# A change to a kernel

A Trainium2 kernel in raw Bass. Each change is traced through the code before it is run; then its result is given, and at the end why.

## The inputs

From the reference program:

~~~python
kernel_name = 'mk_macaron_d1_jaxref_r8_ad4abf'
_drawn_inputs = setup_inputs
def setup_inputs(seed: int=0):
    np.random.seed(seed)
    _w = jnp.asarray
    def _L0_attn_setup():
        import jax, jax.numpy as jnp
        import numpy as np
        B, N, D = (4, 512, 128)
        EPS = 1e-05
        key = jax.random.key(seed)
        kx, kq, kk, kv, ka, kg, ko = jax.random.split(key, 7)
        s = D ** (-0.5)
        return {'x': jax.random.normal(kx, (B, N, D), dtype=jnp.float32), 'gamma': jnp.ones((D,), dtype=jnp.float32), 'wq': jax.random.normal(kq, (D, D), dtype=jnp.float32) * s, 'wk': jax.random.normal(kk, (D, D), dtype=jnp.float32) * s, 'wv': jax.random.normal(kv, (D, D), dtype=jnp.float32) * s, 'wa': jax.random.normal(ka, (D, 2 * D), dtype=jnp.float32) * s, 'wg': jax.random.normal(kg, (D, D), dtype=jnp.float32) * s, 'wo': jax.random.normal(ko, (D, D), dtype=jnp.float32) * s}
    _L0_attn_in = _L0_attn_setup()
    def _L0_ffn_setup():
        import jax, jax.numpy as jnp
        import numpy as np
        B, S, D, E, H = (2, 128, 128, 16, 256)
        TOP_K = 2
        TEMP = 1.0
        key = jax.random.key(seed)
        ks = jax.random.split(key, 4)
        sc_d = 1.0 / np.sqrt(D)
        sc_h = 1.0 / np.sqrt(H)
        return {'x': jax.random.normal(ks[0], (B, S, D), dtype=jnp.float32), 'Wr': jax.random.normal(ks[1], (D, E), dtype=jnp.float32) * sc_d, 'br': jnp.zeros((E,), dtype=jnp.float32), 'W1': jax.random.normal(ks[2], (E, D, H), dtype=jnp.float32) * sc_d, 'b1': jnp.zeros((E, H), dtype=jnp.float32), 'W2': jax.random.normal(ks[3], (E, H, D), dtype=jnp.float32) * sc_h, 'b2': jnp.zeros((E, D), dtype=jnp.float32)}
    _L0_ffn_in = _L0_ffn_setup()
    _d = {'L0_attn_x': _L0_attn_in['x'], 'L0_attn_gamma': _L0_attn_in['gamma'], 'L0_attn_wq': _L0_attn_in['wq'], 'L0_attn_wk': _L0_attn_in['wk'], 'L0_attn_wv': _L0_attn_in['wv'], 'L0_attn_wa': _L0_attn_in['wa'], 'L0_attn_wg': _L0_attn_in['wg'], 'L0_attn_wo': _L0_attn_in['wo'], 'L0_ffn_Wr': _L0_ffn_in['Wr'], 'L0_ffn_br': _L0_ffn_in['br'], 'L0_ffn_W1': _L0_ffn_in['W1'], 'L0_ffn_b1': _L0_ffn_in['b1'], 'L0_ffn_W2': _L0_ffn_in['W2'], 'L0_ffn_b2': _L0_ffn_in['b2']}
    _x0 = _d['L0_attn_x']
    _d['L0_attn_x'] = jax.random.normal(jax.random.fold_in(jax.random.key(seed), 1), (32, 256, 128), dtype=_x0.dtype)
    del _x0
    return _d
def setup_inputs(seed=0):
    import zlib
    import numpy as np
    out = dict(_drawn_inputs(seed))
    spreads = {'L0_attn_gamma': (1.0, 0.2),
     'L0_ffn_br': (0.0, 0.1),
     'L0_ffn_b1': (0.0, 0.1),
     'L0_ffn_b2': (0.0, 0.1)}
    factors = {}
    for name, (base, spread) in spreads.items():
        noise = np.random.default_rng([zlib.crc32(name.encode()), seed]).standard_normal(out[name].shape)
        drawn = base * np.exp(spread * noise) if base else spread * noise
        out[name] = jnp.asarray(drawn.astype(out[name].dtype))
    for name, factor in factors.items():
        out[name] = (out[name] * factor).astype(out[name].dtype)
    return out
~~~

## The kernel

This version passes the check below. Parts that the changes do not touch are left out, as marked.

~~~python
import concourse.bass as bass
from concourse import mybir
from contextlib import ExitStack
P = 128
D = 128
B, N = 32, 256
E, H = 16, 256
G = 4
T = B * N // G // P
C = N // T
BG = B // G
NT = 2 * T + E
NP = NT // 2
SLOTS = 4
XBUF = 3
EPS = 1e-5
TINY = 1e-18
ORDER = [("N", (0, 0), None), ("R", 0, 0), ("K", 0, 0, 0), ("W", 0, 0), ("N", (0, 1), None), ("R", 0, 1), ("K", 0, 1, 0),
         ("W", 0, 1), ("N", (0, 2), None), ("N", (0, 3), None), ("E", 0, 0, 0, 0, 24), ("R", 0, 2), ("G", 0, 0, 0, 4),
         ("K", 0, 2, 0), ("W", 0, 2), ("R", 0, 3), ("E", 0, 1, 0, 0, 12), ("C", 0, 0, 0, 4), ("S", 0), ("N", None, 0),
         ("T", 0), ("A0", 0), ("K", 0, 3, 0), ("A", 0), ("I", 0), ("W", 0, 3), ("A1", 0), ("G", 0, 1, 0, 4),
         ("E", 0, 1, 0, 12, 24), ("E", 0, 2, 0, 0, 12), ("A2", 0), ("A3", 0), ("C", 0, 1, 0, 4), ("S", 1),
         ("E", 0, 2, 0, 12, 24), ("N", (1, 0), 1), ("R", 1, 0), ("T", 1), ("A0", 1), ("G", 0, 2, 0, 4), ("K", 1, 0, 0),
         ("A", 1), ("C", 0, 2, 0, 3), ("I", 1), ("W", 1, 0), ("A1", 1), ("E", 0, 3, 0, 0, 24),
         ("A2", 1), ("C", 0, 2, 3, 4), ("S", 2), ("A3", 1), ("G", 0, 3, 0, 2),
         ("E", 1, 0, 0, 0, 4), ("N", (1, 1), 2), ("R", 1, 1), ("T", 2), ("A0", 2), ("G", 0, 3, 2, 4), ("K", 1, 1, 0),
         ("A", 2), ("C", 0, 3, 0, 4), ("I", 2), ("W", 1, 1), ("A1", 2), ("E", 1, 0, 0, 4, 24), ("E", 1, 1, 0, 0, 4),
         ("A2", 2), ("S", 3), ("A3", 2), ("G", 1, 0, 0, 4),
         ("E", 1, 1, 0, 4, 8), ("N", (1, 2), 3), ("R", 1, 2), ("T", 3), ("A0", 3), ("K", 1, 2, 0),
         ("A", 3), ("C", 1, 0, 0, 4), ("I", 3), ("W", 1, 2), ("A1", 3), ("E", 1, 1, 0, 8, 24), ("E", 1, 2, 0, 0, 8),
         ("A2", 3), ("A3", 3),
         ("E", 1, 2, 0, 8, 12), ("N", (1, 3), None), ("R", 1, 3), ("G", 1, 1, 0, 4), ("K", 1, 3, 0), ("W", 1, 3),
         ("C", 1, 1, 0, 4), ("E", 1, 2, 0, 12, 24), ("E", 1, 3, 0, 0, 24), ("G", 1, 2, 0, 4), ("C", 1, 2, 0, 4),
         ("G", 1, 3, 0, 4), ("C", 1, 3, 0, 4)]
HALVED = ()
SLOT = {(f, g, 0): g for f in range(2) for g in range(G)}
SLOT.update({fg + (1,): G + i for i, fg in enumerate(HALVED)})
TILES = {(f, g, h): T // 2 if (f, g) in HALVED else T for f, g, h in SLOT}
def build(nc, x, gamma, wq, wk, wv, wa, wg, wo, wr, br, w1, b1, w2, b2, out):
    f32, bf16, i32, u32 = mybir.dt.float32, mybir.dt.bfloat16, mybir.dt.int32, mybir.dt.uint32
    ALU = mybir.AluOpType
    ACT = mybir.ActivationFunctionType
    AX = mybir.AxisListType
    ds = bass.ds
    add, sub, mult = ALU.add, ALU.subtract, ALU.mult
    x_v = x.rearrange("(g b) (c l) d -> g (b c) l d", g=G, l=T)
    out_v = out.rearrange("(g b) (c l) d -> g (b c) l d", g=G, l=T)
    slots = len(set(SLOT.values()))
    rows_in = [nc.dram_tensor(f"rows_in{i}", (NT * P, D), f32, kind="Internal").ap() for i in range(slots)]
    rows_out = [nc.dram_tensor(f"rows_out{i}", (NT * P, D), f32, kind="Internal").ap() for i in range(slots)]
    up_weights = nc.dram_tensor("up_weights", (E, D, H + 2), f32, kind="Internal").ap()
    bias2_parts = nc.dram_tensor("bias2_parts", (3, E, D), bf16, kind="Internal").ap()
    kind_no = {}
# ... lines 54 to 57 left out
    gathers = []
    seen, last, pairs = {}, None, 0
    for st in ORDER:
        if st[0] == "E":
            pairs_at[st] = pairs
            pairs += st[5] - st[4]
            pairs_by[st[1:4]] = pairs
        if st[0] == "G" and st[1:3] not in gathers:
            gathers.append(st[1:3])
        ranks_by[st] = seen.get("K", 0)
        kind_no[st] = seen.get(st[0], 0)
        seen[st[0]] = kind_no[st] + 1
        psum_before[st] = last
        if st[0] in ("R", "T", "A", "E", "A3"):
            last = st
    def rows_put(f, g, half):
        rn = kind_no[("R", f, g)]
        return 16 * 2 * (T * (rn // XBUF) + (half + 1) * TILES[f, g, half])
    with ExitStack() as ctx:
        def sb(name, shape, dt):
            return ctx.enter_context(nc.sbuf_tensor(name, shape, dt))
        def sem(name):
            return ctx.enter_context(nc.semaphore(name))
        X = sb("X", [P, G, T, D], f32)
        XL = sb("XL", [P, XBUF, T, D], f32)
        WUP = sb("WUP", [P, SLOTS, 2, H + 2], f32)
        W2 = sb("W2", [P, E * H], f32)
        B2R = sb("B2R", [3, E * D], bf16)
        WA = sb("WA", [P, 6, D], f32)
        WO = sb("WO", [P, D], f32)
        WR = sb("WR", [P, E], f32)
        BR = sb("BR", [P, E], f32)
        GM = sb("GM", [P, 1], f32)
        GS = sb("GS", [P, 1], f32)
        ident = sb("ident", [P, P], f32)
        onesf = sb("onesf", [P, P], f32)
        before = sb("before", [P, P], bf16)
        ones = sb("ones", [P, P], bf16)
        iota_i = sb("iota_i", [P, NT], i32)
        iota_f = sb("iota_f", [P, NT], f32)
        keep = sb("keep", [P, E, T + 1], f32)
        IDX = sb("IDX", [P, G, T, 2], u32)
        WGT = sb("WGT", [P, G, 2, T], f32)
# ... lines 101 to 110 left out
        XT = sb("XT", [P, T * D], f32)
        LG = sb("LG", [P, T, E], f32)
        MX = sb("MX", [P, T, 8], f32)
        IX = sb("IX", [P, T, 8], u32)
        IXF = sb("IXF", [P, T, 2], f32)
# ... lines 116 to 125 left out
        rowf = sb("rowf", [P, T, 2], f32)
        tef = sb("tef", [1, NT], f32)
        tep = sb("tep", [1, NP], f32)
        xs = sb("xs", [P, 2, 4, D], f32)
        xsT = sb("xsT", [P, 2, 2 * P], f32)
        hidT = sb("hidT", [P, 2, 4 * P], f32)
        eo = sb("eo", [P, 2, 4, D], f32)
        got = sb("got", [P, T, 2, D], f32)
        kv = sb("kv", [P, T * P], f32)
        cr = sb("cr", [P, T, P], f32)
        ci = sb("ci", [P, T, P], f32)
        qg = sb("qg", [P, T * P], f32)
        S = sb("S", [P, 4 * T * P], f32)
        scratch = sb("scratch", [P, 1024], f32)
        W = T * P
        tmp = [S[:, i * W:(i + 1) * W] for i in range(4)]
        XN = kv[:].rearrange("p (l d) -> p l d", l=T)
        def spans(buf, rows, count):
            return buf.rearrange("p (f j c) -> p f j c", f=rows, j=count)
        span2, span4 = spans(S[:, 0:2 * W], 4, T // 2), spans(S[:, 2 * W:3 * W], 4, T // 4)
        span8, span16 = spans(scratch[:], 4, T // 8), spans(XT[:, 0:4 * P], 4, 1)
        before2 = spans(S[:, 3 * W:4 * W], 2, T // 2)
        Y = XT[:, 0:4 * P].rearrange("p (f b c) -> p f b c", f=4, b=BG)
        zeros = kv[:]
        b2f = S[0:E, 0:D]
        b2p = S[0:E, 1024:2048].bitcast(bf16)[:, 0:3 * D].rearrange("e (k h) -> e k h", k=3)
        hot = scratch[:, 0:512].rearrange("p (k t e) -> p k t e", k=2, t=T)
        sel = scratch[:, 512:1024].rearrange("p (k t e) -> p k t e", k=2, t=T)
        tcmp = scratch[0:1, 0:NT * E].rearrange("p (t e) -> p t e", t=NT)
        ps = [ctx.enter_context(nc.psum_tensor(f"bank{i}", [P, 512], f32)) for i in range(8)]
        x_in = [sem(f"x_in{g}") for g in range(G)]
        zeroed = [sem(f"zeroed{i}") for i in range(slots)]
        w_in, down_in, up_put = sem("w_in"), sem("down_in"), sem("up_put")
        bias_in, parts_out, bias_rows = sem("bias_in"), sem("parts_out"), sem("bias_rows")
        consts, zero_ready, parts_ready = sem("consts"), sem("zero_ready"), sem("parts_ready")
        dve_chain, pool_chain = sem("dve_chain"), sem("pool_chain")
        rank_read, x_added, gs_ready = sem("rank_read"), sem("x_added"), sem("gs_ready")
        xl_ready, xt_ps, xt_sb, logits_ps = sem("xl_ready"), sem("xt_ps"), sem("xt_sb"), sem("logits_ps")
        gap_ready, gap_exp, mask_ready, rank_ps, rows_ready = (sem("gap_ready"), sem("gap_exp"), sem("mask_ready"),
                                                             sem("rank_ps"), sem("rows_ready"))
        scattered = [sem(f"scattered{i}") for i in range(XBUF)]
        logits_read = sem("logits_read")
        norm_ready, xn_ready_act = sem("norm_ready"), sem("xn_ready_act")
        qg_ready = sem("qg_ready")
        xs_in = [sem(f"xs_in{i}") for i in range(2)]
        eo_out = [sem(f"eo_out{i}") for i in range(2)]
        up_in = [sem(f"up_in{i}") for i in range(SLOTS)]
        xsT_ps, xsT_sb, hid_ps, hid_sb = sem("xsT_ps"), sem("xsT_sb"), sem("hid_ps"), sem("hid_sb")
        eo_ps, eo_sb = sem("eo_ps"), sem("eo_sb")
        got_in = [sem(f"got_in{i}") for i in range(4)]
        combined = sem("combined")
        xn_ready, xnT_ps, xnT_sb = sem("xn_ready"), sem("xnT_ps"), sem("xnT_sb")
        proj_ps, proj_act, proj_dve = sem("proj_ps"), sem("proj_act"), sem("proj_dve")
        r2_ready, r_ready, log_ready, inv_ready = sem("r2_ready"), sem("r_ready"), sem("log_ready"), sem("inv_ready")
        m_ready = sem("m_ready")
        y_ready, wo_ps, stored = sem("y_ready"), sem("wo_ps"), sem("stored")
        block = ctx.enter_context(nc.Block())
        small_weights, down_weights, up_parts = 9 * 16, 2 * 16, 3 * 16
        @block.sync
        def _(sp):
# ... lines 186 to 200 left out
            sp.wait_ge(zero_ready, 1)
            def clear(slot):
                for i in range(NT // T):
                    sp.dma_start(rows_in[slot][i * P * T:(i + 1) * P * T, :].rearrange("(p t) d -> p (t d)", p=P),
                                 zeros).then_inc(zeroed[slot], 16)
            for g in range(G):
                clear(g)
# ... lines 208 to 212 left out
                                     w2.rearrange("e (c h) o -> c h e o", c=2)[c]).then_inc(down_in, 16)
                    sp.wait_ge(parts_ready, 1)
                    sp.dma_start(bias2_parts.rearrange("k e h -> e k h"), b2p).then_inc(parts_out, 16)
                    sp.wait_ge(parts_out, 16)
                    sp.dma_start(B2R[:], bias2_parts.rearrange("k e h -> k (e h)")).then_inc(bias_rows, 16)
                if g + 2 < G:
                    sp.dma_start(X[:, g + 2, :, :], x_v[g + 2]).then_inc(x_in[g + 2], 16)
            sp.wait_ge(up_put, up_parts)
            def experts(at, f, g, half, lo, hi):
                rn, slot = kind_no[("R", f, g)], SLOT[f, g, half]
                def load_rows(d, old=True):
                    if old:
                        sp.wait_ge(xsT_ps, at - 2 + d * 2)
                def load_weights(d, v, old=True):
                    words = sp.value_load(TE4[0:1, slot, ds(d + lo // 2, 1)], min_val=0, max_val=E ** 4 - 1)
                    for h in range(2):
                        u = 2 * v + h
                        if old:
                            sp.wait_ge(hid_sb, at + (h - 3) + d * 2)
                        for a in range(2):
                            e = (words // E ** (2 * h + a)) % E if 2 * h + a < 3 else words // E ** 3
                            sp.dma_start(WUP[:, u, a, :],
                                         up_weights[ds(e, 1), :, :].rearrange("o d h -> (o d) h")).then_inc(up_in[u], 16)
                def rows(d, v):
                    sp.dma_start(xs[:, v, :, :],
                                 rows_in[slot][ds((d + lo // 2) * 4 * P, 4 * P), :].rearrange("(q p) d -> p q d", p=P)).then_inc(xs_in[v], 16)
                sp.wait_ge(rows_ready, kind_no[("K", f, g, half)] + 1)
                load_weights(0, 0, at > 0)
                sp.wait_ge(scattered[rn % XBUF], rows_put(f, g, half))
                for d in range(2):
                    load_rows(d, at > 0)
                    rows(d, d)
                load_weights(1, 1, at > 0)
                if hi - lo > SLOTS:
                    with sp.Fori(1, (hi - lo) // SLOTS) as q:
                        for v in range(2):
                            load_rows(q * 2 + v)
                            rows(q * 2 + v, v)
                            load_weights(q * 2 + v, v)
            waiting = []
            for st in ORDER:
                if st[0] == "E":
                    experts(pairs_at[st], *st[1:])
                    for cn, g in waiting:
                        sp.wait_ge(combined, 4 * (cn + 1))
                        sp.dma_start(out_v[g], X[:, g, :, :]).then_inc(stored, 16)
                    waiting = []
                if st[0] == "C" and st[1] == 1 and st[4] == 4:
                    waiting.append((gathers.index(st[1:3]), st[2]))
            for cn, g in waiting:
                sp.wait_ge(combined, 4 * (cn + 1))
                sp.dma_start(out_v[g], X[:, g, :, :]).then_inc(stored, 16)
            sp.wait_ge(stored, 16 * G)
            for u in range(2):
                sp.wait_ge(eo_out[u], 16 * (pairs // SLOTS))
        @block.gpsimd
        def _(pool):
            chain = [0]
            def link(ins):
                chain[0] += 1
                ins.then_inc(pool_chain, 1)
                pool.wait_ge(pool_chain, chain[0])
            pool.memset(zeros, 0.0).then_inc(zero_ready, 1)
            pool.memset(ones[:], 1.0)
            link(pool.memset(onesf[:], 1.0))
            pool.affine_select(out=ident[:], in_=onesf[:], compare_op=ALU.is_equal, fill=0.0, base=0,
                               pattern=[[-1, P]], channel_multiplier=1)
            pool.affine_select(out=before[:], in_=onesf[:], compare_op=ALU.is_gt, fill=0.0, base=0,
                               pattern=[[1, P]], channel_multiplier=-1)
            link(pool.iota(iota_i[:], [[1, NT]], base=0, channel_multiplier=0))
            link(pool.memset(keep[:], 1.0))
            pool.memset(keep[:, :, 0:1], 0.0)
            pool.tensor_copy(iota_f[:], iota_i[:]).then_inc(consts, 1)
            def scatter(n, f, g, half):
                slot, tiles = SLOT[f, g, half], TILES[f, g, half]
                b = kind_no[("R", f, g)] % XBUF
                pool.wait_ge(rows_ready, n + 1)
                pool.wait_ge(zeroed[slot], 16 * (NT // T))
                for j in range(half * tiles, (half + 1) * tiles):
                    for k in range(2):
                        pool.indirect_dma_start(rows_in[slot], bass.IndirectOffsetOnAxis(IDX[:, g, j, k:k + 1], 0),
                                                XL[:, b, j, :], None).then_inc(scattered[b], 16)
            def gather(n, f, g, lo, hi):
                half = lo * T // 4 // TILES[f, g, 0]
                for u in range(2):
                    pool.wait_ge(eo_out[u], 16 * (pairs_by[f, g, half] // SLOTS))
                if n > 0:
                    pool.wait_ge(combined, n * 4)
                for j in range(lo * T // 4, hi * T // 4):
                    for k in range(2):
                        pool.indirect_dma_start(got[:, j, k, :], None, rows_out[SLOT[f, g, half]],
                                                bass.IndirectOffsetOnAxis(IDX[:, g, j, k:k + 1], 0)).then_inc(got_in[j // 4], 16)
            def normalize(n, g):
                pool.wait_ge(norm_ready, n + 1)
                for j in range(T // 2):
                    ins = pool.tensor_scalar(XN[:, j, :], X[:, g, j, :], rs[:, T + j:T + j + 1], nb[:, T + j:T + j + 1],
                                             mult, add)
                    if j % 4 == 3:
                        ins.then_inc(xn_ready, 1)
            def gate(n):
                pool.wait_ge(proj_act, 20 * (n + 1))
                pool.tensor_tensor(qg[:], qg[:], tmp[3], mult).then_inc(qg_ready, 1)
            for st in ORDER:
                if st[0] == "N" and st[1] is not None and st[2] is not None:
                    normalize(kind_no[st], st[2])
                if st[0] == "A1":
# ... lines 319 to 324 left out
        def _(act):
            def normalize(normed, g):
                act.wait_ge(norm_ready, normed)
                for j in range(T // 2, T):
                    ins = act.activation(XN[:, j, :], X[:, g, j, :], ACT.Identity,
                                         scale=rs[:, T + j:T + j + 1], bias=nb[:, T + j:T + j + 1])
                    if j % 4 == 3:
                        ins.then_inc(xn_ready_act, 1)
            def route(n):
                for i in range(4):
                    act.wait_ge(xt_ps, 4 * n + i + 1)
                    act.activation(XT[:, i * 512:(i + 1) * 512], ps[i][:], ACT.Copy).then_inc(xt_sb, 1)
            def weigh(n):
                act.wait_ge(gap_ready, n + 1)
                act.activation(gexp[:], gap[:], ACT.Exp).then_inc(gap_exp, 1)
            def experts(at, f, g, half, lo, hi):
                pairs = hi - lo
                def gelu(m, v, u):
                    act.wait_ge(hid_ps, at + m + 1)
                    for k in range(4):
                        ins = act.activation(hidT[:, v, k * P:(k + 1) * P], ps[2 + v][:, k * P:(k + 1) * P], ACT.Gelu,
                                             bias=WUP[:, u, k // 2, H + k % 2:H + k % 2 + 1])
                    ins.then_inc(hid_sb, 1)
                def move_eo(m, u, q=None):
                    act.wait_ge(eo_ps, at + m + 1)
                    if q is not None and u % 2 == 0:
                        act.wait_ge(eo_out[u // 2], 16 * (at // SLOTS + q))
                    act.activation(eo[:, u // 2, u % 2 * 2:u % 2 * 2 + 2, :].rearrange("p a b -> p (a b)"),
                                   ps[6 + u % 2][:, 0:256], ACT.Copy).then_inc(eo_sb, 1)
                def store(m, u):
                    act.wait_ge(eo_sb, at + m + 2)
                    act.dma_start(rows_out[SLOT[f, g, half]][ds((m + lo) * 2 * P, 4 * P), :].rearrange("(q p) d -> p q d", p=P),
                                  eo[:, u // 2, :, :]).then_inc(eo_out[u // 2], 16)
                def move_xsT(m, v):
                    act.wait_ge(xsT_ps, at + m + 1)
                    act.activation(xsT[:, v, :], ps[v][:, 0:256], ACT.Copy).then_inc(xsT_sb, 1)
                def step(m, u, q, static):
                    if not static or m < pairs:
                        gelu(m, u % 2, u)
                    if u % 2 == 1 and (not static or m >= 3):
                        store(m - 3, (u - 3) % SLOTS)
                    if not static or m + 2 < pairs:
                        move_xsT(m + 2, u % 2)
                    if not static or m >= 1:
                        late = q + (u - 1) // SLOTS
                        move_eo(m - 1, (u - 1) % SLOTS, late if not static or late + at > 0 else None)
                move_xsT(0, 0)
                move_xsT(1, 1)
                first = min(pairs, SLOTS if at else 2 * SLOTS)
                for m in range(first):
                    step(m, m % SLOTS, m // SLOTS, True)
                if first < pairs - SLOTS:
                    with act.Fori(first // SLOTS, pairs // SLOTS - 1) as q:
                        for u in range(SLOTS):
                            step(q * SLOTS + u, u, q, False)
                for m in range(max(first, pairs - SLOTS), pairs + 1):
                    step(m, m % SLOTS, m // SLOTS, True)
                store(pairs - 2, (pairs - 2) % SLOTS)
            def turn(n, routed):
                act.wait_ge(logits_ps, routed)
                for i in range(4):
                    act.wait_ge(xnT_ps, 4 * n + i + 1)
                    act.activation(XT[:, i * 512:(i + 1) * 512], ps[i][:], ACT.Copy, scale=GS[:, 0:1]).then_inc(xnT_sb, 1)
            def product(n, k):
                act.wait_ge(proj_ps, 24 * n + k + 1)
                return ps[(6 + k) % 8][:]
# ... lines 391 to 403 left out
            def invert(n):
                act.wait_ge(r_ready, n + 1)
                act.activation(tmp[0], tmp[2], ACT.Ln).then_inc(log_ready, 1)
                act.wait_ge(log_ready, n + 1)
                act.activation(tmp[0], tmp[0], ACT.Exp, scale=-1.0).then_inc(inv_ready, 1)
            def gate(n):
                act.activation(tmp[1], tmp[2], ACT.Sigmoid).then_inc(m_ready, 1)
                for blk in range(4):
                    cols = slice(blk * 512, (blk + 1) * 512)
                    act.activation(qg[:, cols], product(n, 16 + 2 * blk), ACT.Copy).then_inc(proj_act, 1)
                    ins = act.activation(tmp[3][:, cols], product(n, 17 + 2 * blk), ACT.Silu)
                    ins.then_inc(proj_act, 1)
# ... lines 416 to 439 left out
        def _(pe):
# ... lines 441 to 472 left out
            def rank(n):
                pe.wait_ge(mask_ready, n + 1)
                flat = mask[:].rearrange("p t e -> p (t e)")
                pe.matmul(ps[5][:, 0:T * E], before[:], flat, start=True, stop=True)
                pe.matmul(ps[5][:, T * E:2 * T * E], ones[:], flat, start=True, stop=True).then_inc(rank_ps, 1)
            def experts(st, f, g, half, lo, hi):
                at, pairs, slot = pairs_at[st], hi - lo, SLOT[f, g, half]
                free_banks(st)
                pe.wait_ge(rows_ready, kind_no[("K", f, g, half)] + 1)
                if at == 0:
                    pe.wait_ge(bias_rows, 16)
                    pe.wait_ge(down_in, down_weights)
                def turn_x(m, u, q):
                    if u % 2 == 0:
                        pe.wait_ge(xs_in[u // 2], 16 * (at // SLOTS + q + 1))
                    for a in range(2):
                        ins = pe.transpose(ps[u % 2][:, a * P:(a + 1) * P], xs[:, u // 2, u % 2 * 2 + a, :], ident[:])
                    ins.then_inc(xsT_ps, 1)
                def up(m, u, q):
                    pe.wait_ge(up_in[u], 32 * (at // SLOTS + q + 1))
                    pe.wait_ge(xsT_sb, at + m + 1)
                    for a in range(2):
                        for c in range(2):
                            k = 2 * a + c
                            ins = pe.matmul(ps[2 + u % 2][:, k * P:(k + 1) * P], WUP[:, u, a, c * P:(c + 1) * P],
                                            xsT[:, u % 2, a * P:(a + 1) * P], start=True, stop=True)
                    ins.then_inc(hid_ps, 1)
                def experts_of(m):
                    both = pe.value_load(TE2[0:1, slot, ds(m + lo, 1)], min_val=0, max_val=E * E - 1)
                    return both % E, both // E
                def down(m, v, pair, old, static):
                    pe.wait_ge(hid_sb, at + m + 1)
                    if static and m == 0 and psum_before[st][0] == "A3":
                        pe.wait_ge(x_added, 4 * (kind_no[psum_before[st]] + 1))
                    if old:
                        pe.wait_ge(eo_sb, at + m - 1)
                    for a, e in enumerate(pair):
                        o = ps[6 + v][:, a * D:(a + 1) * D]
                        for c in range(2):
                            pe.matmul(o, hidT[:, v, (2 * a + c) * P:(2 * a + c + 1) * P],
                                      W2[:, ds(e * H + c * D, D)], start=(c == 0), stop=False)
                        ins = pe.matmul(o, ones[0:3, :], B2R[:, ds(e * D, D)], start=False, stop=True)
                    ins.then_inc(eo_ps, 1)
                def step(m, u, q, static):
                    if not static or m < pairs:
                        up(m, u, q)
                    if not static or m >= 1:
                        pair = experts_of(m - 1)
                    if not static or m + 2 < pairs:
                        turn_x(m + 2, (u + 2) % SLOTS, q + (u + 2) // SLOTS)
                    if not static or m >= 1:
                        down(m - 1, (u - 1) % 2, pair, not static or m >= 3, static)
                turn_x(0, 0, 0)
                turn_x(1, 1, 0)
                for m in range(SLOTS):
                    step(m, m, 0, True)
                if pairs > 2 * SLOTS:
                    with pe.Fori(1, pairs // SLOTS - 1) as q:
                        for u in range(SLOTS):
                            step(q * SLOTS + u, u, q, False)
                for m in range(max(SLOTS, pairs - SLOTS), pairs + 1):
                    step(m, m % SLOTS, m // SLOTS, True)
            def turn(st, n):
                free_banks(st)
                for i in range(4):
                    if i < 2:
                        pe.wait_ge(xn_ready, 2 * n + i + 1)
                    else:
                        pe.wait_ge(xn_ready_act, 2 * n + i - 1)
                    for j in range(4):
                        ins = pe.transpose(ps[i][:, j * P:(j + 1) * P], XN[:, 4 * i + j, :], ident[:])
                    ins.then_inc(xnT_ps, 1)
# ... lines 545 to 564 left out
            def project(st, n, g):
                free_banks(st)
                pe.wait_ge(y_ready, n + 1)
                for i in range(4):
                    for j in range(4):
                        ins = pe.matmul(ps[4 + i][:, j * D:(j + 1) * D], kv[:, (4 * i + j) * P:(4 * i + j + 1) * P], WO[:],
                                        start=True, stop=True)
                    ins.then_inc(wo_ps, 1)
            routed = 0
            for st in ORDER:
                if st[0] == "R":
                    route(st, kind_no[st])
                    routed += 1
                if st[0] == "K" and st[3] == 0:
                    rank(kind_no[("R",) + st[1:3]])
                if st[0] == "E":
                    experts(st, *st[1:])
                if st[0] == "T":
                    turn(st, kind_no[st])
                if st[0] == "A0":
                    attention(kind_no[st], routed, ranks_by[st], range(2))
                if st[0] == "A":
                    attention(kind_no[st], routed, ranks_by[st], range(2, 24))
                if st[0] == "A3":
                    project(st, kind_no[st], st[1])
        @block.vector
        def _(dve):
            chain = [0]
            def link(ins, times=1):
                chain[0] += times
                ins.then_inc(dve_chain, 1)
                dve.wait_ge(dve_chain, chain[0])
            def measure(g, col):
                for j in range(T):
                    ins = dve.bn_stats(stats[:, col + j, :], X[:, g, j, :])
                link(ins)
            def norm(n, router, ga):
                if router is not None and router[0] == 0:
                    dve.wait_ge(x_in[router[1]], 16)
                if router is not None:
                    measure(router[1], 0)
                c = slice(0 if router else T, T if ga is None else 2 * T)
                dve.tensor_tensor(df[:, c], stats[:, c, 1], stats[:, c, 4], sub)
                dve.tensor_tensor(var[:, c], stats[:, c, 2], stats[:, c, 5], add)
                link(dve.tensor_tensor(m2[:, c], stats[:, c, 1], stats[:, c, 4], add))
                if router is not None:
                    r = slice(0, T)
                    dve.tensor_scalar(var[:, r], var[:, r], 1.0 / D, EPS, mult, add)
                    ins = dve.scalar_tensor_tensor(out=df[:, r], in0=df[:, r], scalar=0.25, in1=df[:, r], op0=mult, op1=mult)
                if ga is not None:
                    a = slice(T, 2 * T)
                    dve.tensor_scalar(var[:, a], var[:, a], (D + EPS) / D, EPS * EPS, mult, add)
                    ins = dve.scalar_tensor_tensor(out=df[:, a], in0=df[:, a], scalar=0.25 * (D + EPS), in1=df[:, a],
                                                   op0=mult, op1=mult)
                link(ins)
                link(dve.tensor_tensor(var[:, c], var[:, c], df[:, c], add))
                dve.tensor_scalar(vh[:, c], var[:, c], -0.5, None, mult)
                link(dve.tensor_scalar(rs[:, c].bitcast(i32), var[:, c].bitcast(i32), -0.5, float(0x5f3759df), mult, add))
                for _ in range(3):
                    link(dve.tensor_tensor(na[:, c], rs[:, c], rs[:, c], mult))
                    link(dve.tensor_tensor(na[:, c], na[:, c], vh[:, c], mult))
                    link(dve.scalar_tensor_tensor(out=rs[:, c], in0=na[:, c], scalar=1.5, in1=rs[:, c], op0=add, op1=mult))
                dve.scalar_tensor_tensor(out=nb[:, c], in0=m2[:, c], scalar=-0.5, in1=rs[:, c],
                                         op0=mult, op1=mult).then_inc(norm_ready, 1)
                dve.wait_ge(norm_ready, n + 1)
                if router is not None:
                    rn = kind_no[("R",) + router]
                    if rn >= XBUF:
                        dve.wait_ge(scattered[rn % XBUF], 16 * 2 * T * (rn // XBUF))
                    normalize(router[1], XL[:, rn % XBUF, :, :], 0, T, xl_ready)
                else:
                    for i in range(slots):
                        dve.wait_ge(zeroed[i], 16 * (NT // T))
                    normalize(ga, XN, T, T // 2, xn_ready)
            def normalize(g, out, col, tiles, ready):
                for j in range(tiles):
                    ins = dve.tensor_scalar(out[:, j, :], X[:, g, j, :], rs[:, col + j:col + j + 1], nb[:, col + j:col + j + 1],
                                            mult, add)
                    if j % 4 == 3:
                        ins.then_inc(ready, 1)
            def route(n, f, g):
                xl = XL[:, n % XBUF, :, :]
                dve.wait_ge(xl_ready, (T // 4) * (n + 1))
                xg = X[:, g, :, :].rearrange("p t d -> p (t d)")
# ... lines 649 to 665 left out
                dve.tensor_tensor(mask[:], hot[:, 0, :, :], hot[:, 1, :, :], add).then_inc(mask_ready, 1)
            def rank(n, f, g, half):
                slot, tiles = SLOT[f, g, half], TILES[f, g, half]
                mine = slice(half * tiles, (half + 1) * tiles)
                link(dve.memset(cnt[:] if tiles < T else cnt[:, :, 0:1], 0.0))
                dve.wait_ge(rank_ps, kind_no[("R", f, g)] + 1)
                counts = ps[5][:, T * E:2 * T * E].rearrange("p (t e) -> p e t", t=T)
# ... lines 673 to 691 left out
                dve.tensor_copy(IDX[:, g, mine, :], rowf[:, mine, :])
                link(dve.tensor_tensor(tcmp, iota_f[0:1, :].unsqueeze(2).broadcast_to([1, NT, E]),
                                       cum[0:1, :].unsqueeze(1).broadcast_to([1, NT, E]), ALU.is_ge))
                link(dve.tensor_reduce(tef[:].unsqueeze(2), tcmp, AX.X, add))
# ... lines 696 to 702 left out
            def weigh(n, g):
                dve.wait_ge(gap_exp, n + 1)
                link(dve.tensor_scalar(den[:], gexp[:], 1.0, None, add))
                link(dve.reciprocal(den[:], den[:]))
                link(dve.tensor_scalar(WGT[:, g, 0, :], den[:], 0.5, None, mult))
                link(dve.tensor_tensor(WGT[:, g, 1, :], WGT[:, g, 0, :], gexp[:], mult))
            def combine(n, g, lo, hi):
                for q in range(lo, hi):
                    dve.wait_ge(got_in[q], 16 * 8 * (n + 1))
                    for k in range(2):
# ... lines 713 to 715 left out
                        if k == 0:
                            link(ins)
                    ins.then_inc(combined, 1)
                dve.wait_ge(combined, 4 * n + hi)
            def attention(n, g):
                dve.wait_ge(proj_act, 20 * n + 8)
                dve.scalar_tensor_tensor(out=tmp[0], in0=tmp[0], scalar=TINY * TINY, in1=tmp[1],
                                         op0=add, op1=add).then_inc(r2_ready, 1)
                for blk in range(4):
                    cols = slice(blk * 512, (blk + 1) * 512)
                    dve.wait_ge(proj_act, 20 * n + 8 + blk + 1)
                    dve.wait_ge(proj_ps, 24 * n + 8 + 2 * (blk + 1))
                    dve.tensor_tensor(kv[:, cols], ps[(7 + 2 * blk) % 8][:], kv[:, cols], mult).then_inc(proj_dve, 1)
            def gate(n):
                crf, cif = cr[:].rearrange("p l c -> p (l c)"), ci[:].rearrange("p l c -> p (l c)")
                dve.wait_ge(inv_ready, n + 1)
                dve.wait_ge(proj_ps, 24 * (n + 1))
                link(dve.tensor_tensor(XT[:], tmp[2], tmp[0], mult))
                link(dve.scalar_tensor_tensor(out=tmp[0], in0=XT[:], scalar=2.0, in1=tmp[0], op0=sub, op1=mult))
                dve.wait_ge(m_ready, n + 1)
                link(dve.scalar_tensor_tensor(out=tmp[0], in0=tmp[0], scalar=-1.0, in1=tmp[1], op0=mult, op1=mult))
                dve.scalar_tensor_tensor(out=crf, in0=crf, scalar=TINY, in1=tmp[0], op0=add, op1=mult)
                link(dve.tensor_tensor(cif, cif, tmp[0], mult))
            def scan(n):
                k3, q3 = kv[:].rearrange("p (l c) -> p l c", l=T), qg[:].rearrange("p (l c) -> p l c", l=T)
                even, odd = slice(0, T, 2), slice(1, T, 2)
                half = T // 2
                u1, u2 = (XT[:, i * half * P:(i + 1) * half * P].rearrange("p (j c) -> p j c", j=half) for i in range(2))
                for o, x1, x0 in ((span2[:, 2], cr, cr), (u1, ci, ci), (span2[:, 3], cr, ci), (u2, ci, cr),
                                  (span2[:, 0], cr, k3), (span2[:, 1], ci, k3)):
# ... lines 746 to 749 left out
                link(dve.tensor_tensor(span2[:, 0], span2[:, 0], k3[:, odd, :], add))
                for low, high, m in ((span2, span4, 4), (span4, span8, 2), (span8, span16, 1)):
                    for j in range(0, m, 2):
                        w = min(m, 2)
                        p1, p2 = (XT[:, i:i + 4 * w * P].rearrange("p (f j c) -> p f j c", f=4, j=w)
                                  for i in ((0, 1024) if w == 2 else (512, 1024)))
                        first, second = slice(2 * j, 2 * (j + w), 2), slice(2 * j + 1, 2 * (j + w), 2)
                        for p, f in ((p1, 2), (p2, 3)):
                            ins = dve.tensor_tensor(p, low[:, f:f + 1, second, :].broadcast_to([P, 4, w, P]),
                                                    low[:, :, first, :], mult)
                        link(ins)
                        dve.tensor_tensor(high[:, 0:4:2, j:j + w, :], p1[:, 0:4:2], p2[:, 1:4:2], sub)
                        ins = dve.tensor_tensor(high[:, 1:4:2, j:j + w, :], p1[:, 1:4:2], p2[:, 0:4:2], add)
                        link(ins)
                    link(dve.tensor_tensor(high[:, 0:2], high[:, 0:2], low[:, 0:2, 1:2 * m:2, :], add))
                for d, rows in ((1, 4), (2, 4), (4, 4), (8, 2), (4, 2), (2, 2), (1, 2)):
                    first = 2 * d - 1 if rows == 4 or 2 * d == C else 3 * d - 1
                    to, at = slice(first, C, 2 * d), slice(first - d, C - d, 2 * d)
                    m = len(range(first, C, 2 * d))
                    p1, p2 = (XT[:, i:i + rows * BG * m].rearrange("p (f b c) -> p f b c", f=rows, b=BG)
                              for i in (512, 1024))
                    for p, f in ((p1, 2), (p2, 3)):
                        ins = dve.tensor_tensor(p, Y[:, f:f + 1, :, to].broadcast_to([P, rows, BG, m]),
                                                Y[:, 0:rows, :, at], mult)
                    link(ins)
                    link(dve.tensor_tensor(p1[:, 0:2], p1[:, 0:2], Y[:, 0:2, :, to], add))
                    dve.tensor_tensor(Y[:, 0:rows:2, :, to], p1[:, 0:rows:2], p2[:, 1:rows:2], sub)
                    link(dve.tensor_tensor(Y[:, 1:rows:2, :, to], p1[:, 1:rows:2], p2[:, 0:rows:2], add))
                dve.wait_ge(qg_ready, n + 1)
                start = before2[:, :, 0, :].rearrange("p f (b c) -> p f b c", b=BG)
                dve.memset(start[:, :, :, 0:1], 0.0)
                link(dve.tensor_copy(start[:, :, :, 1:C], Y[:, 0:2, :, 0:C - 1]))
                for low, m in ((span8, 1), (span4, 2), (span2, 4)):
                    gap_ = half // m
                    at, to = slice(0, half, gap_), slice(gap_ // 2, half, gap_)
                    p1 = XT[:, 512:512 + 2 * m * P].rearrange("p (f j c) -> p f j c", f=2, j=m)
                    p2 = scratch[:] if m == 4 else XT[:, 1024:1024 + 2 * m * P]
                    p2 = p2.rearrange("p (f j c) -> p f j c", f=2, j=m)
                    for p, f in ((p1, 2), (p2, 3)):
                        ins = dve.tensor_tensor(p, low[:, f:f + 1, 0:2 * m:2, :].broadcast_to([P, 2, m, P]),
                                                before2[:, :, at, :], mult)
                    link(ins)
                    dve.tensor_tensor(before2[:, 0, to, :], p1[:, 0], p2[:, 1], sub)
                    link(dve.tensor_tensor(before2[:, 1, to, :], p1[:, 1], p2[:, 0], add))
                    link(dve.tensor_tensor(before2[:, :, to, :], before2[:, :, to, :], low[:, 0:2, 0:2 * m:2, :], add))
                h, ai_h = span2[:, 0], span2[:, 1]
# ... lines 796 to 798 left out
                link(dve.tensor_tensor(h, h, k3[:, even, :], add))
                dve.tensor_tensor(k3[:, 1:T - 1:2, :], before2[:, 0, 1:half, :], q3[:, 1:T - 1:2, :], mult)
                dve.tensor_tensor(k3[:, T - 1, :], span16[:, 0, 0, :], q3[:, T - 1, :], mult)
                dve.tensor_tensor(k3[:, even, :], h, q3[:, even, :], mult).then_inc(y_ready, 1)
            def add_attention(n, g):
                for i in range(4):
                    dve.wait_ge(wo_ps, 4 * n + i + 1)
                    xq = X[:, g, 4 * i:4 * i + 4, :].rearrange("p t d -> p (t d)")
                    dve.tensor_tensor(xq, ps[4 + i][:], xq, add).then_inc(x_added, 1)
                dve.wait_ge(x_added, 4 * (n + 1))
# ... lines 809 to 814 left out
            dve.wait_ge(w_in, small_weights)
            for st in ORDER:
                if st[0] == "S":
                    measure(st[1], T)
# ... lines 819 to 830 left out
                if st[0] == "A1":
                    gate(kind_no[st])
                if st[0] == "A2":
                    scan(kind_no[st])
                if st[0] == "A3":
                    add_attention(kind_no[st], st[1])
_INS = ["L0_attn_x", "L0_attn_gamma", "L0_attn_wq", "L0_attn_wk", "L0_attn_wv", "L0_attn_wa", "L0_attn_wg", "L0_attn_wo",
        "L0_ffn_Wr", "L0_ffn_br", "L0_ffn_W1", "L0_ffn_b1", "L0_ffn_W2", "L0_ffn_b2"]
def kernel(**inputs):
# ... lines 840 to 844 left out
    for name in _INS:
        a = np.ascontiguousarray(inputs[name])
        arrays["in_" + name] = a
        args.append(nc.dram_tensor("in_" + name, a.shape, mybir.dt.from_np(a.dtype), kind="ExternalInput").ap())
    args.append(nc.dram_tensor("out_0", (B, N, D), mybir.dt.float32, kind="ExternalOutput").ap())
# ... lines 850 to 852 left out
~~~

## The check

Each version is built for the chip and then run in the instruction-level simulator with its race detector on. The run must end, and the outputs must be finite and agree with the reference within bounds. A version can fail by a data race, a semaphore race, a deadlock, NaN or inf, wrong values, a read of memory that it has not written, or a refusal by the build. The simulator fills memory that was never written with NaN and refuses most reads of bytes that still belong to an earlier tile. The race detector takes semaphore waits and drains, with what follows from them, as order. Queue order serves between TensorE's matmuls and transposes, except in the row-tile case below; on another engine it does not order a compute instruction's write after an earlier compute instruction's read, whatever the distance. It also counts as data races, when nothing orders them, two engines on one PSUM bank and 32-partition quadrant, reads included; two matmuls from different row tiles of one tiling mode into one bank and quadrant; and two Pool instructions in which different Q7 cores both read or both write the same 16 partitions, the cores being counted from each operand's start partition. A wait on an engine's compute instruction covers its earlier compute instructions. Most reads of SBUF or PSUM bytes last written under another tensor's name are refused, padding included.

## Change 1, to the kernel above

~~~diff
--- before.py
+++ after.py
@@ -15,24 +15,26 @@
 XBUF = 3
 EPS = 1e-5
 TINY = 1e-18
-ORDER = [("N", (0, 0), None), ("R", 0, 0), ("K", 0, 0, 0), ("W", 0, 0), ("N", (0, 1), None), ("R", 0, 1), ("K", 0, 1, 0),
-         ("W", 0, 1), ("N", (0, 2), None), ("N", (0, 3), None), ("E", 0, 0, 0, 0, 24), ("R", 0, 2), ("G", 0, 0, 0, 4),
-         ("K", 0, 2, 0), ("W", 0, 2), ("R", 0, 3), ("E", 0, 1, 0, 0, 12), ("C", 0, 0, 0, 4), ("S", 0), ("N", None, 0),
+ORDER = [("N", (0, 0), None), ("R", 0, 0), ("K", 0, 0, 0), ("K", 0, 0, 1), ("W", 0, 0), ("N", (0, 1), None), ("R", 0, 1),
+         ("E", 0, 0, 0, 0, 4), ("K", 0, 1, 0), ("W", 0, 1), ("N", (0, 2), None), ("E", 0, 0, 0, 4, 16), ("R", 0, 2), ("N", (0, 3), None),
+         ("G", 0, 0, 0, 2), ("E", 0, 0, 1, 0, 16), ("G", 0, 0, 2, 4), ("C", 0, 0, 0, 2), ("K", 0, 2, 0), ("W", 0, 2),
+         ("R", 0, 3), ("E", 0, 1, 0, 0, 8), ("C", 0, 0, 2, 4), ("S", 0), ("N", None, 0),
          ("T", 0), ("A0", 0), ("K", 0, 3, 0), ("A", 0), ("I", 0), ("W", 0, 3), ("A1", 0), ("G", 0, 1, 0, 4),
-         ("E", 0, 1, 0, 12, 24), ("E", 0, 2, 0, 0, 12), ("A2", 0), ("A3", 0), ("C", 0, 1, 0, 4), ("S", 1),
-         ("E", 0, 2, 0, 12, 24), ("N", (1, 0), 1), ("R", 1, 0), ("T", 1), ("A0", 1), ("G", 0, 2, 0, 4), ("K", 1, 0, 0),
+         ("E", 0, 1, 0, 8, 24), ("E", 0, 2, 0, 0, 8), ("A2", 0), ("A3", 0), ("C", 0, 1, 0, 4), ("S", 1),
+         ("E", 0, 2, 0, 8, 24), ("N", (1, 0), 1), ("R", 1, 0), ("T", 1), ("A0", 1), ("G", 0, 2, 0, 4), ("K", 1, 0, 0),
          ("A", 1), ("C", 0, 2, 0, 3), ("I", 1), ("W", 1, 0), ("A1", 1), ("E", 0, 3, 0, 0, 24),
          ("A2", 1), ("C", 0, 2, 3, 4), ("S", 2), ("A3", 1), ("G", 0, 3, 0, 2),
          ("E", 1, 0, 0, 0, 4), ("N", (1, 1), 2), ("R", 1, 1), ("T", 2), ("A0", 2), ("G", 0, 3, 2, 4), ("K", 1, 1, 0),
          ("A", 2), ("C", 0, 3, 0, 4), ("I", 2), ("W", 1, 1), ("A1", 2), ("E", 1, 0, 0, 4, 24), ("E", 1, 1, 0, 0, 4),
-         ("A2", 2), ("S", 3), ("A3", 2), ("G", 1, 0, 0, 4),
-         ("E", 1, 1, 0, 4, 8), ("N", (1, 2), 3), ("R", 1, 2), ("T", 3), ("A0", 3), ("K", 1, 2, 0),
+         ("A2", 2), ("S", 3), ("A3", 2), ("G", 1, 0, 0, 2),
+         ("E", 1, 1, 0, 4, 8), ("N", (1, 2), 3), ("R", 1, 2), ("T", 3), ("A0", 3), ("G", 1, 0, 2, 4), ("K", 1, 2, 0),
          ("A", 3), ("C", 1, 0, 0, 4), ("I", 3), ("W", 1, 2), ("A1", 3), ("E", 1, 1, 0, 8, 24), ("E", 1, 2, 0, 0, 8),
          ("A2", 3), ("A3", 3),
-         ("E", 1, 2, 0, 8, 12), ("N", (1, 3), None), ("R", 1, 3), ("G", 1, 1, 0, 4), ("K", 1, 3, 0), ("W", 1, 3),
-         ("C", 1, 1, 0, 4), ("E", 1, 2, 0, 12, 24), ("E", 1, 3, 0, 0, 24), ("G", 1, 2, 0, 4), ("C", 1, 2, 0, 4),
-         ("G", 1, 3, 0, 4), ("C", 1, 3, 0, 4)]
-HALVED = ()
+         ("E", 1, 2, 0, 8, 12), ("N", (1, 3), None), ("R", 1, 3), ("G", 1, 1, 0, 4), ("K", 1, 3, 0), ("K", 1, 3, 1), ("W", 1, 3),
+         ("C", 1, 1, 0, 4), ("E", 1, 2, 0, 12, 24), ("E", 1, 3, 0, 0, 16), ("G", 1, 2, 0, 4),
+         ("C", 1, 2, 0, 4), ("E", 1, 3, 1, 0, 16), ("G", 1, 3, 0, 2), ("C", 1, 3, 0, 2), ("G", 1, 3, 2, 4),
+         ("C", 1, 3, 2, 4)]
+HALVED = ((0, 0), (1, 3))
 SLOT = {(f, g, 0): g for f in range(2) for g in range(G)}
 SLOT.update({fg + (1,): G + i for i, fg in enumerate(HALVED)})
 TILES = {(f, g, h): T // 2 if (f, g) in HALVED else T for f, g, h in SLOT}
@@ -71,8 +73,11 @@
         if st[0] in ("R", "T", "A", "E", "A3"):
             last = st
     def rows_put(f, g, half):
+        if half == 1:
+            return XBUF + SLOT[f, g, 1] - G, 16 * 2 * TILES[f, g, 1]
         rn = kind_no[("R", f, g)]
-        return 16 * 2 * (T * (rn // XBUF) + (half + 1) * TILES[f, g, half])
+        return rn % XBUF, 16 * 2 * sum(TILES[st[1], st[2], 0] for st in kind_no if st[0] == "R"
+                                       and kind_no[st] <= rn and kind_no[st] % XBUF == rn % XBUF)
     with ExitStack() as ctx:
         def sb(name, shape, dt):
             return ctx.enter_context(nc.sbuf_tensor(name, shape, dt))
@@ -136,14 +141,14 @@
         ci = sb("ci", [P, T, P], f32)
         qg = sb("qg", [P, T * P], f32)
         S = sb("S", [P, 4 * T * P], f32)
-        scratch = sb("scratch", [P, 1024], f32)
+        scratch = sb("scratch", [P, 512 + NT * E], f32)
         W = T * P
         tmp = [S[:, i * W:(i + 1) * W] for i in range(4)]
         XN = kv[:].rearrange("p (l d) -> p l d", l=T)
         def spans(buf, rows, count):
             return buf.rearrange("p (f j c) -> p f j c", f=rows, j=count)
         span2, span4 = spans(S[:, 0:2 * W], 4, T // 2), spans(S[:, 2 * W:3 * W], 4, T // 4)
-        span8, span16 = spans(scratch[:], 4, T // 8), spans(XT[:, 0:4 * P], 4, 1)
+        span8, span16 = spans(scratch[:, 0:1024], 4, T // 8), spans(XT[:, 0:4 * P], 4, 1)
         before2 = spans(S[:, 3 * W:4 * W], 2, T // 2)
         Y = XT[:, 0:4 * P].rearrange("p (f b c) -> p f b c", f=4, b=BG)
         zeros = kv[:]
@@ -151,7 +156,7 @@
         b2p = S[0:E, 1024:2048].bitcast(bf16)[:, 0:3 * D].rearrange("e (k h) -> e k h", k=3)
         hot = scratch[:, 0:512].rearrange("p (k t e) -> p k t e", k=2, t=T)
         sel = scratch[:, 512:1024].rearrange("p (k t e) -> p k t e", k=2, t=T)
-        tcmp = scratch[0:1, 0:NT * E].rearrange("p (t e) -> p t e", t=NT)
+        tcmp = scratch[0:1, 512:512 + NT * E].rearrange("p (t e) -> p t e", t=NT)
         ps = [ctx.enter_context(nc.psum_tensor(f"bank{i}", [P, 512], f32)) for i in range(8)]
         x_in = [sem(f"x_in{g}") for g in range(G)]
         zeroed = [sem(f"zeroed{i}") for i in range(slots)]
@@ -163,7 +168,7 @@
         xl_ready, xt_ps, xt_sb, logits_ps = sem("xl_ready"), sem("xt_ps"), sem("xt_sb"), sem("logits_ps")
         gap_ready, gap_exp, mask_ready, rank_ps, rows_ready = (sem("gap_ready"), sem("gap_exp"), sem("mask_ready"),
                                                              sem("rank_ps"), sem("rows_ready"))
-        scattered = [sem(f"scattered{i}") for i in range(XBUF)]
+        scattered = [sem(f"scattered{i}") for i in range(XBUF + len(HALVED))]
         logits_read = sem("logits_read")
         norm_ready, xn_ready_act = sem("norm_ready"), sem("xn_ready_act")
         qg_ready = sem("qg_ready")
@@ -219,7 +224,7 @@
                     sp.dma_start(X[:, g + 2, :, :], x_v[g + 2]).then_inc(x_in[g + 2], 16)
             sp.wait_ge(up_put, up_parts)
             def experts(at, f, g, half, lo, hi):
-                rn, slot = kind_no[("R", f, g)], SLOT[f, g, half]
+                slot = SLOT[f, g, half]
                 def load_rows(d, old=True):
                     if old:
                         sp.wait_ge(xsT_ps, at - 2 + d * 2)
@@ -238,7 +243,8 @@
                                  rows_in[slot][ds((d + lo // 2) * 4 * P, 4 * P), :].rearrange("(q p) d -> p q d", p=P)).then_inc(xs_in[v], 16)
                 sp.wait_ge(rows_ready, kind_no[("K", f, g, half)] + 1)
                 load_weights(0, 0, at > 0)
-                sp.wait_ge(scattered[rn % XBUF], rows_put(f, g, half))
+                which, count = rows_put(f, g, half)
+                sp.wait_ge(scattered[which], count)
                 for d in range(2):
                     load_rows(d, at > 0)
                     rows(d, d)
@@ -260,9 +266,11 @@
                 if st[0] == "C" and st[1] == 1 and st[4] == 4:
                     waiting.append((gathers.index(st[1:3]), st[2]))
             for cn, g in waiting:
-                sp.wait_ge(combined, 4 * (cn + 1))
-                sp.dma_start(out_v[g], X[:, g, :, :]).then_inc(stored, 16)
-            sp.wait_ge(stored, 16 * G)
+                for i in range(2):
+                    sp.wait_ge(combined, 4 * cn + 2 * (i + 1))
+                    half = slice(i * T // 2, (i + 1) * T // 2)
+                    sp.dma_start(out_v[g][:, half, :], X[:, g, half, :]).then_inc(stored, 16)
+            sp.wait_ge(stored, 16 * (G + len(waiting)))
             for u in range(2):
                 sp.wait_ge(eo_out[u], 16 * (pairs // SLOTS))
         @block.gpsimd
@@ -285,22 +293,23 @@
             pool.tensor_copy(iota_f[:], iota_i[:]).then_inc(consts, 1)
             def scatter(n, f, g, half):
                 slot, tiles = SLOT[f, g, half], TILES[f, g, half]
-                b = kind_no[("R", f, g)] % XBUF
+                b, (which, _) = kind_no[("R", f, g)] % XBUF, rows_put(f, g, half)
                 pool.wait_ge(rows_ready, n + 1)
                 pool.wait_ge(zeroed[slot], 16 * (NT // T))
                 for j in range(half * tiles, (half + 1) * tiles):
                     for k in range(2):
                         pool.indirect_dma_start(rows_in[slot], bass.IndirectOffsetOnAxis(IDX[:, g, j, k:k + 1], 0),
-                                                XL[:, b, j, :], None).then_inc(scattered[b], 16)
+                                                XL[:, b, j, :], None).then_inc(scattered[which], 16)
             def gather(n, f, g, lo, hi):
                 half = lo * T // 4 // TILES[f, g, 0]
+                rows = (2 * TILES[f, g, half] + E) * P
                 for u in range(2):
                     pool.wait_ge(eo_out[u], 16 * (pairs_by[f, g, half] // SLOTS))
                 if n > 0:
                     pool.wait_ge(combined, n * 4)
                 for j in range(lo * T // 4, hi * T // 4):
                     for k in range(2):
-                        pool.indirect_dma_start(got[:, j, k, :], None, rows_out[SLOT[f, g, half]],
+                        pool.indirect_dma_start(got[:, j, k, :], None, rows_out[SLOT[f, g, half]][0:rows, :],
                                                 bass.IndirectOffsetOnAxis(IDX[:, g, j, k:k + 1], 0)).then_inc(got_in[j // 4], 16)
             def normalize(n, g):
                 pool.wait_ge(norm_ready, n + 1)
@@ -629,8 +638,10 @@
                 dve.wait_ge(norm_ready, n + 1)
                 if router is not None:
                     rn = kind_no[("R",) + router]
-                    if rn >= XBUF:
-                        dve.wait_ge(scattered[rn % XBUF], 16 * 2 * T * (rn // XBUF))
+                    for st in kind_no:
+                        if st[0] == "K" and kind_no[("R",) + st[1:3]] == rn - XBUF:
+                            which, count = rows_put(*st[1:])
+                            dve.wait_ge(scattered[which], count)
                     normalize(router[1], XL[:, rn % XBUF, :, :], 0, T, xl_ready)
                 else:
                     for i in range(slots):
@@ -783,7 +794,7 @@
                     gap_ = half // m
                     at, to = slice(0, half, gap_), slice(gap_ // 2, half, gap_)
                     p1 = XT[:, 512:512 + 2 * m * P].rearrange("p (f j c) -> p f j c", f=2, j=m)
-                    p2 = scratch[:] if m == 4 else XT[:, 1024:1024 + 2 * m * P]
+                    p2 = scratch[:, 0:1024] if m == 4 else XT[:, 1024:1024 + 2 * m * P]
                     p2 = p2.rearrange("p (f j c) -> p f j c", f=2, j=m)
                     for p, f in ((p1, 2), (p2, 3)):
                         ins = dve.tensor_tensor(p, low[:, f:f + 1, 0:2 * m:2, :].broadcast_to([P, 2, m, P]),
~~~

### Trace

1. The hunks, in order.
   - ORDER is rewritten. (0,0) and (1,3) get two K and two sets of E/G/C, E segments become 4, 12, 16, 8 and 16 long, and G(1,0) is split. HALVED is filled, so `SLOT` gains slots 4 and 5 and `slots` is 6.
   - `rows_put` returns a semaphore index and a count.
   - `scratch` is 512 + 768 = 1280 words. `span8` and `p2` are cut to 0:1024, and `tcmp` moves to words 512:1280.
   - `scattered` has 5 semaphores.
   - SP takes index and count from `rows_put`, and the last output store is split in two.
   - The Pool scatter increments `scattered[which]`, and the gather reads a sliced `rows_out`.
   - The Vector norm waits per K of the previous user of its XL slot.

2. Constants: T=16, C=16, BG=8, NT=48, NP=24. A halved group has TILES 8, so it needs 2*8+16 = 32 tiles, or 16 pairs. ORDER gives E(0,0,0) 0–4 and 4–16, E(0,0,1) 0–16, and E(1,3,h) 0–16. The unhalved groups still cover 0–24: (0,1) and (0,2) as 8+16, (1,0) as 4+20, (1,1) as 4+4+16, (1,2) as 8+4+12. Every segment is a multiple of SLOTS=4, so `at // SLOTS` stays exact.

3. Space. `scratch` grows by 1 KiB. Tensors in the left-out lines (TE2, TE4 and others) prevent forming a total. The printed tensors add to about 206,000 bytes of the about 208 KiB left after the DMA scratch. Nothing printed shows an overflow.

4. `rows_put`. Half 1 gives index 3+4-4=3 for (0,0) and 3+5-4=4 for (1,3), with count 16*2*8=256; the list length is 5. For half 0, residue 0 holds R numbers 0, 3, 6 with tiles 8, 16, 16, so counts 256, 768, 1280. Residue 1 holds 1, 4, 7 with 16, 16, 8: 512, 1024, 1280. Pool posts 16 per indirect DMA, two per tile, on the same index, so sums match waits. Can a later scatter fill the wait of 256 on index 0? The next one there is K(0,3), whose XL data is written after the Vector norm for R 3 waited for 256. That wait closes it.

5. XL reuse. At N(0,3), rn=3, the loop over `kind_no` finds K(0,0,0) and K(0,0,1), and waits for `scattered[0]`≥256 and `scattered[3]`≥256 before XL[:,0] is overwritten. At N(1,0), rn=4, it finds K(0,1,0) and waits 512. For rn<3 nothing matches. Both halves of tiles 0–7 and 8–15 are covered. Pool issues these scatters ahead of its first G, so no cycle forms here.

6. The first E is now four pairs with at=0, a new combination.
   - SP: `load_weights(0,0,False)`, rows 0 and 1, then `load_weights(1,1,False)` fill four weight slots and both xs buffers. The Fori is skipped, since 4 > 4 is false.
   - PE: steps 0–3, then m=4 does only `down(3)`.
   - ScalarE: first=min(4,8)=4. m=3 does `store(0,0)`, m=4 moves eo 3 with late=1+(-1)//4=0 and at=0, so no wait, and the final `store(2,2)` follows. eo[1] is first used here, so no wait is needed.

7. The second E has at=4 and 12 pairs. SP waits `hid_sb`≥4-3=1 for weight slot 0 and `xsT_ps`≥2 for xs[0]; both come from the first E. PE waits `xs_in`≥16*(1+0+1)=32, the second load. ScalarE waits `eo_out[0]`≥16 before rewriting eo[0]. first=4, the Fori runs q=1, then m=8 to 12. E(0,0,1) has at=16: `up_in`≥32*5, matching four earlier rounds. Closes.

8. Does K(0,0,1) find its inputs? PE `rank` runs only for half 0, while Vector waits `rank_ps`≥R+1 for both halves and reads ps[5] twice. The next ps[5] write, rank of R(0,1), waits `mask_ready`≥2, which Vector posts after K(0,0,1). Experts use banks 0–3, 6 and 7, so E between R(0,1) and K(0,1) leaves bank 5 alone. `free_banks` and parts of rank are left out. `ranks_by` counts K entries, which suits one `rank_read` per K.

9. `hot` and `tcmp`. The old tcmp, words 0:768, would destroy `hot` in partition 0 between the two K. The new one starts at 512, past `hot`, and lies over `sel`. Is sel still being read? `IDX` is copied from rowf before tcmp is written; the formation of rowf from sel is in left-out lines. The printed tcmp chain ends in `link(dve.tensor_reduce(tef...`, which orders the next sel write. `span8` keeps 1024 words, so its reshape to 4*2*128 stays exact, and `p2` at m=4 needs 2*4*128=1024.

10. Zeroing of slots 4 and 5. The printed loop clears g in 0..3. Pool waits `zeroed[slot]`≥48 and Vector waits for all `range(slots)`. Lines 208–212 stand directly after `clear(g)` and are left out, so where slots 4 and 5 are cleared is not shown. `slots` already sizes the buffers and semaphores, so no failure can be claimed.

11. Gather. For (0,0): lo=0 gives half 0, lo=2 gives 8//8=1. The waits are `eo_out[u]`≥16*(16//4)=64 and then 128. Unhalved G(1,0,2,4): 8//16=0. The slice 0:4096 is exactly the 32 tiles stored by 16 pairs, so rows 4096–6143 of slot 4, never written, are outside the operand. The slice starts at row 0, so indices need no shift. Full groups get 6144. Slots 0 and 4 are separate DRAM tensors, so gathering half 0 beside half 1's stores touches different bytes.

12. Cross-engine order at the start. Pool: K00, K001, K01, G(0,0,0,2), G(0,0,2,4), K02. PE: R0, K00, R1, E4, K01, E12, R2, E16, K02, R3. Vector reaches K02 after C(0,0,0,2), which needs the first gather, which needs E12. No expert segment waits on a later Vector step. The second gather needs E16, whose scatter K001 is already out. PE's first E also needs `bias_rows`; SP issues that after `parts_ready`, whose Vector producer is left out, so its place is not guessed at.

13. The later moves. G(1,0,2,4) goes behind Pool's normalize for N(1,2),3. That waits for `norm_ready`, which Vector posts before C(1,0), so nothing loops. `gathers` lists each group once, giving (1,3) index 7. G(1,3,0,2) waits `combined`≥28, met by C(1,2).

14. Output. C(1,2) is flushed after E(1,3,1), so `waiting` at the end holds only (7,3). The waits are 30 and 32. The first covers q=0,1, tiles 0–7, while Vector writes 8–15. `out_v[g][:, half, :]` and X both are [128,8,128]. Increments are 3*16+2*16=80, equal to 16*(4+1). Closes.

15. Forecast. Every printed count and range agrees. The riskiest new access is the overwrite of XL[:,0] at N(0,3), closed by the loop waiting on both `rows_put` results. What remains lies in left-out lines: zeroing of slots 4 and 5, table sizes, and where the bias parts are formed. None is shown to fail, so a pass is expected.

Verdict before the run: it passes the check (chance of passing: 77 in 100).

### Result

The version passed the check.

## Why change 1 passed

A near version failed with a semaphore race:

~~~text
SemaphoreRace: SP (I-138) waits for semaphore $133 scattered0 >= 256, which can be met by Pool (I-3485) (incremented it to 16), Pool (I-3488) (incremented it to 32), Pool (I-3491) (incremented it to 48), Pool (I-3494) (incremented it to 64), Pool (I-3497) (incremented it to 80), Pool (I-3500) (incremented it to 96), Pool (I-3503) (incremented it to 112), Pool (I-3506) (incremented it to 128), Pool (I-3509) (incremented it to 144), Pool (I-3512) (incremented it to 160), Pool (I-3515) (incremented it to 176), Pool (I-3518) (incremented it to 192), Pool (I-3521) (incremented it to 208), Pool (I-3524) (incremented it to 224), Pool (I-3527) (incremented it to 240), Pool (I-3530) (incremented it t [cut]
~~~

From that version to this one (the hunks that bear on the fault; 2 others are left out):

~~~diff
--- before.py
+++ after.py
@@ -74,6 +74,9 @@
             last = st
     def rows_put(f, g, half):
+        if half == 1:
+            return XBUF + SLOT[f, g, 1] - G, 16 * 2 * TILES[f, g, 1]
         rn = kind_no[("R", f, g)]
-        return 16 * 2 * (T * (rn // XBUF) + (half + 1) * TILES[f, g, half])
+        return rn % XBUF, 16 * 2 * sum(TILES[st[1], st[2], 0] for st in kind_no if st[0] == "R"
+                                       and kind_no[st] <= rn and kind_no[st] % XBUF == rn % XBUF)
     with ExitStack() as ctx:
         def sb(name, shape, dt):
@@ -166,5 +169,5 @@
         gap_ready, gap_exp, mask_ready, rank_ps, rows_ready = (sem("gap_ready"), sem("gap_exp"), sem("mask_ready"),
                                                              sem("rank_ps"), sem("rows_ready"))
-        scattered = [sem(f"scattered{i}") for i in range(XBUF)]
+        scattered = [sem(f"scattered{i}") for i in range(XBUF + len(HALVED))]
         logits_read = sem("logits_read")
         norm_ready, xn_ready_act = sem("norm_ready"), sem("xn_ready_act")
@@ -241,5 +244,6 @@
                 sp.wait_ge(rows_ready, kind_no[("K", f, g, half)] + 1)
                 load_weights(0, 0, at > 0)
-                sp.wait_ge(scattered[rn % XBUF], rows_put(f, g, half))
+                which, count = rows_put(f, g, half)
+                sp.wait_ge(scattered[which], count)
                 for d in range(2):
                     load_rows(d, at > 0)
@@ -290,5 +294,5 @@
             def scatter(n, f, g, half):
                 slot, tiles = SLOT[f, g, half], TILES[f, g, half]
-                b = kind_no[("R", f, g)] % XBUF
+                b, (which, _) = kind_no[("R", f, g)] % XBUF, rows_put(f, g, half)
                 pool.wait_ge(rows_ready, n + 1)
                 pool.wait_ge(zeroed[slot], 16 * (NT // T))
@@ -296,7 +300,8 @@
                     for k in range(2):
                         pool.indirect_dma_start(rows_in[slot], bass.IndirectOffsetOnAxis(IDX[:, g, j, k:k + 1], 0),
-                                                XL[:, b, j, :], None).then_inc(scattered[b], 16)
+                                                XL[:, b, j, :], None).then_inc(scattered[which], 16)
             def gather(n, f, g, lo, hi):
                 half = lo * T // 4 // TILES[f, g, 0]
+                rows = (2 * TILES[f, g, half] + E) * P
                 for u in range(2):
                     pool.wait_ge(eo_out[u], 16 * (pairs_by[f, g, half] // SLOTS))
@@ -634,6 +639,8 @@
                 if router is not None:
                     rn = kind_no[("R",) + router]
-                    if rn >= XBUF:
-                        dve.wait_ge(scattered[rn % XBUF], 16 * 2 * T * (rn // XBUF))
+                    for st in kind_no:
+                        if st[0] == "K" and kind_no[("R",) + st[1:3]] == rn - XBUF:
+                            which, count = rows_put(*st[1:])
+                            dve.wait_ge(scattered[which], count)
                     normalize(router[1], XL[:, rn % XBUF, :, :], 0, T, xl_ready)
                 else:
~~~

The easiest place to break was SP's wait for half 0 of group (0,0). Both halves scatter 8 tiles × 2 indirect DMAs × 16 = 256, from the same `XL` buffer. In the near version both posted to `scattered[b]` with b = 0, and the two waits were 16*2*8 = 256 and 512. Pool issues `("K", 0, 0, 1)` right after `("K", 0, 0, 0)`, waiting only for `rows_ready` and `zeroed[slot]`. No printed line makes it wait until SP's wait for 256 has passed or until half 0's increments have arrived (`zeroed[slot]` counts only the clearing DMAs), so half 1's increments can help fill 256 before half 0's rows have landed.

The message names SP (I-138) and `scattered0 >= 256`; its list is cut at Pool (I-3530), so that it runs on into half 1's DMAs is likely, not shown.

Here `return XBUF + SLOT[f, g, 1] - G, 16 * 2 * TILES[f, g, 1]` gives half 1 index 3 with 256, `XBUF + len(HALVED)` makes it exist, and scatter and SP use the same `which`. The `XL` reuse wait covers both indices. The next user of index 0, R(0,3)'s scatter, needs `XL` data written only after Vector's own wait for 256.

The deciding rule is the message's, and the DMA page agrees: two DMAs in flight on one semaphore can satisfy a wait early. The near version was not run on a chip.

The trace in hindsight. Step 4 decided it: index 3 with 256 for half 1, index 0 with 256, 768, 1280, index 1 with 512, 1024, 1280. It asked only whether a later group's scatter could fill index 0, never whether half 1 would have, so the reason for the split went unsaid. Step 15 ranked the `XL[:,0]` overwrite as riskiest, where the near version failed at SP's wait. Recounted: 32 tiles, 4096 rows, `eo_out` 64 and 128, `stored` 80, SBUF 205,992 printed bytes.

Steps 3, 8, 9, 10 and 12 rested partly on left-out lines; the pass settles, in the simulator, that the build finds space, slots 4 and 5 are zeroed, and the first experts segment gets its biases.

To carry over. When one batch of DMAs is split into parts that are waited for separately, check that a wait for the first part cannot be met by increments of the second already in flight: give each part its own semaphore, or order the second after the wait or after the first part's increments.
